# A change to a kernel

A Trainium2 kernel in Tile for eight cores. Each change is traced through the code before it is run; then its result is given, and at the end why.

## The inputs

From the reference program:

~~~python
kernel_name = 'mk_conv_attn_hybrid_d2_conv_nhwc256_r2_b9772a'
~~~

The reference program's inputs, by name, type and shape, before any split over the cores:

~~~text
x: bfloat16 [8, 32, 32, 128]
L0_conv_dw1: bfloat16 [128]
L0_conv_pw1: bfloat16 [128, 128]
L0_conv_b1: bfloat16 [128]
L0_conv_dw2: bfloat16 [128]
L0_conv_pw2: bfloat16 [128, 128]
L0_conv_b2: bfloat16 [128]
L0_conv_gamma: bfloat16 [1]
L1_attn_W_in: bfloat16 [584, 128]
L1_attn_conv_w: bfloat16 [320, 4]
L1_attn_conv_b: bfloat16 [320]
L1_attn_dt_bias: bfloat16 [8]
L1_attn_A_log: bfloat16 [8]
L1_attn_Dp: bfloat16 [8]
L1_attn_gnorm_w: bfloat16 [256]
L1_attn_norm_w: bfloat16 [128]
L1_attn_W_out: bfloat16 [128, 256]
L1_ffn_router_w: bfloat16 [8, 128]
L1_ffn_w1: bfloat16 [8, 341, 128]
L1_ffn_w2: bfloat16 [8, 128, 341]
L1_ffn_w3: bfloat16 [8, 341, 128]
~~~

## The kernel

This version passes the check below.

~~~python
from concourse import mybir
BF = mybir.dt.bfloat16
F32 = mybir.dt.float32
U32 = mybir.dt.uint32
ACT = mybir.ActivationFunctionType
ALU = mybir.AluOpType
AX = mybir.AxisListType
P = 128
NB = 8
E, H = 8, 341
HC = 3
EPS_F32 = 1.1920928955078125e-07
ND = 2
POOL_DTRI = (7,)
NPE = 3
def input_shard_spec():
    return {"x": (("core_a", "core_b", "hbm"), None, None, None)}
def kernel(tc, ins, outs):
    nc = tc.nc
    V, S, G, T, Y = nc.vector, nc.scalar, nc.gpsimd, nc.tensor, nc.sync
    out = outs[0]
    with (
        tc.sbuf_pool(name="sb", bufs=1) as sb,
        tc.sbuf_pool(name="wk", bufs=2) as wk,
    ):
        def load(name, shape, ap, eng=Y):
            t = sb.tile(shape, BF, name=name)
            eng.dma_start(out=t[:], in_=ap)
            return t
        def col(ap):
            return ap.rearrange("(p o) -> p o", o=1)
        def row_bc(ap, n):
            return ap.rearrange("(o n) -> o n", o=1).broadcast_to([P, n])
        warm = sb.tile([P, 512], BF, name="warm")
        V.memset(warm[:], 0.0)
        ident = sb.tile([P, P], BF, name="ident")
        G.memset(ident[:], 0.0)
        G.affine_select(out=ident[:], in_=ident[:], compare_op=ALU.not_equal, fill=1.0, base=0,
                        pattern=[[-1, P]], channel_multiplier=1)
        X = sb.tile([P, NB, P], BF, name="X")
        xv = ins["x"].rearrange("o h w c -> (o h w) c").rearrange("(f p b) c -> f p b c", f=2, p=P)
        Y.dma_start(out=X[:, 0:4, :], in_=xv[0])
        pw1 = load("pw1", [P, P], ins["L0_conv_pw1"][:, :], S)
        dw1 = load("dw1", [P, 1], col(ins["L0_conv_dw1"]), S)
        Y.dma_start(out=X[:, 4:8, :], in_=xv[1])
        b1 = load("b1", [P, 1], col(ins["L0_conv_b1"]), Y)
        pw2 = load("pw2", [P, P], ins["L0_conv_pw2"][:, :], Y)
        dw2 = load("dw2", [P, 1], col(ins["L0_conv_dw2"]), Y)
        S.preload_act_table_set("natural_log_exp_and_others")
        wp = sb.tile([P, 18, P], BF, name="wp")
        G.memset(wp[:, 2, :], 0.0)
        G.memset(wp[64:128, 5:15:3, :], 0.0)
        G.memset(wp[:, 17, :], 0.0)
        win = sb.tile([P, 2, P], BF, name="win")
        Y.dma_start(out=win[:], in_=ins["L1_attn_W_in"][256:512, :].rearrange("(j p) c -> p j c", p=P))
        Y.dma_start(out=wp[0:72, 2, :], in_=ins["L1_attn_W_in"][512:584, :])
        convw = sb.tile([P, 3, 4], BF, name="convw")
        Y.dma_start(out=convw[:, 0:2, :], in_=ins["L1_attn_conv_w"][0:256, :].rearrange("(j p) k -> p j k", p=P))
        Y.dma_start(out=convw[0:64, 2, :], in_=ins["L1_attn_conv_w"][256:320, :])
        Y.dma_start(out=wp[:, 0:2, :], in_=ins["L1_attn_W_in"][0:256, :].rearrange("(j p) c -> p j c", p=P))
        b2r = load("b2r", [P, P], row_bc(ins["L0_conv_b2"], P))
        gam = load("gam", [P, 1], row_bc(ins["L0_conv_gamma"], 1))
        normw = load("normw", [P, 1], col(ins["L1_attn_norm_w"]))
        wout = load("wout", [P, 256], ins["L1_attn_W_out"][:, :], Y)
        gnr = load("gnr", [P, 256], row_bc(ins["L1_attn_gnorm_w"], 256), Y)
        Y.dma_start(out=wp[0:8, 17, :], in_=ins["L1_ffn_router_w"][:, :])
        convbr = sb.tile([P, 320], BF, name="convbr")
        G.memset(convbr[:], 0.0)
        Y.dma_start(out=convbr[0:1, :], in_=ins["L1_attn_conv_b"].rearrange("(o n) -> o n", o=1))
        dtb = load("dtb", [P, 8], row_bc(ins["L1_attn_dt_bias"], 8), Y)
        alog = load("alog", [P, 8], row_bc(ins["L1_attn_A_log"], 8), Y)
        dpr = load("dpr", [P, 8], row_bc(ins["L1_attn_Dp"], 8), Y)
        wnat = sb.tile([P, 3, E * HC * P], BF, name="wnat", tag="wnat")
        w1n, w3n = (wnat[:, i, :].rearrange("p (e j n) -> p e j n", e=E, j=HC) for i in range(2))
        w2n = wnat[:, 2, :].rearrange("p (e h) -> p e h", e=E)
        onesr = sb.tile([P, P], BF, name="onesr")
        G.memset(onesr[:], 1.0)
        onesc = sb.tile([P, 1], BF, name="onesc")
        G.memset(onesc[:], 1.0)
        mhalf = sb.tile([P, NB], F32, name="mhalf")
        G.memset(mhalf[:], -0.5)
        b1f = sb.tile([P, 1], F32, name="b1f")
        w1s = sb.tile([P, P], BF, name="w1s")
        t = sb.tile([P, NB, P], F32, name="t")
        xnT = sb.tile([P, 3 + NB * P], BF, name="xnT")
        G.memset(xnT[:, 0:3], 0.0)
        base = sb.tile([P, NB, P], F32, name="base")
        t2 = sb.tile([P, NB, P], F32, name="t2")
        with (
            tc.psum_pool(name="psA", bufs=3, reuse_waits="tile") as psA,
tc.psum_pool(name="psB", bufs=1, reuse_waits="tile") as psB,
            tc.psum_pool(name="psY", bufs=1, reuse_waits="tile") as psY,
        ):
            def bankA(name, dtype=F32):
                return psA.tile([P, 1024 if dtype == F32 else 2048], dtype, name=name, tag="A")
            def bankB(name, dtype=F32):
                return psB.tile([P, 512 if dtype == F32 else 1024], dtype, name=name, tag="B")
            def bankY(name, dtype=F32):
                return psY.tile([P, 512 if dtype == F32 else 1024], dtype, name=name, tag="Y")
            xT = sb.tile([P, NB * P], BF, name="xT", tag="xT")
            qT = sb.tile([P, NB * P], BF, name="qT")
            Vt = sb.tile([P, NB, P], BF, name="Vt")
            xb = sb.tile([P, NB, P], F32, name="xb", tag="xb")
            b2g = sb.tile([P, P], F32, name="b2g")
            w2s = sb.tile([P, P], BF, name="w2s")
            ENG = mybir.EngineType
            manual = {ENG.PE, ENG.Activation, ENG.DVE, ENG.SP}
            with tc.manual_schedule(engines=manual):
                def keepwarm(out, n):
                    T.matmul(out=out[:, 0:n], lhsT=warm[:, 0:P], rhs=warm[:, 0:n], start=True, stop=True,
                             skip_group_check=True)
                pts, pqs = [], []
                pd = bankA("pd")
                for _ in range(5):
                    keepwarm(pd, 512)
                for hf in range(2):
                    pts.append((bankB, bankY)[hf]("pxT", BF))
                    for b in range(4):
                        T.transpose(out=pts[hf][:, b * P:(b + 1) * P], in_=X[:, hf * 4 + b, :], identity=ident[:])
                V.tensor_scalar(out=w1s[:], in0=pw1[:], scalar1=dw1[:], scalar2=None, op0=ALU.mult)
                for hf in range(2):
                    hs = slice(hf * 512, (hf + 1) * 512)
                    V.tensor_copy(out=xT[:, hs], in_=pts[hf][:, 0:512])
                    if hf == 0:
                        V.tensor_copy(out=b1f[:], in_=b1[:])
                    pq = bankA("pq")
                    T.matmul(out=pq[:, 0:512], lhsT=w1s[:], rhs=xT[:, hs], start=True, stop=True)
                    keepwarm(pq[:, 512:1024], 512)
                    S.activation(out=qT[:, hs], in_=pq[:, 0:512], func=ACT.Identity, bias=b1f[:])
                V.tensor_scalar(out=w2s[:], in0=pw2[:], scalar1=dw2[:], scalar2=None, op0=ALU.mult)
            for j in range(3):
                n, src = (P, win[:, j, :]) if j < 2 else (64, wp[0:64, 2, :])
                G.tensor_tensor(out=wp[0:n, 3 + j:15:3, :], in0=src.unsqueeze(1).broadcast_to([n, 4, P]),
                                in1=convw[0:n, j, :].unsqueeze(2).broadcast_to([n, 4, P]), op=ALU.mult)
            normwf = sb.tile([P, 1], F32, name="normwf")
            G.tensor_copy(out=normwf[:], in_=normw[:])
            G.tensor_scalar(out=b2g[:], in0=b2r[:], scalar1=gam[:], scalar2=None, op0=ALU.mult)
            for hf in range(2):
                G.tensor_tensor(out=xb[:, hf * 4:hf * 4 + 4, :], in0=X[:, hf * 4:hf * 4 + 4, :],
                                in1=b2g[:].unsqueeze(1).broadcast_to([P, 4, P]), op=ALU.add)
            G.tensor_tensor(out=wp[:, 15:17, :].rearrange("p j n -> p (j n)"), in0=wout[:], in1=gnr[:], op=ALU.mult)
            negm = sb.tile([P, NB], F32, name="negm")
            rsum = sb.tile([P, NB], F32, name="rsum")
            rs = sb.tile([P, NB], F32, name="rs")
            stats = sb.tile([P, NB, 6], F32, name="stats")
            mv = sb.tile([P, NB, 2], F32, name="mv")
            sc = sb.tile([P, 2, 2, 4], F32, name="sc")
            sn = sb.tile([P, 2, 3, 4], F32, name="sn")
            xn = sb.tile([P, NB, P], BF, name="xn")
            PTs, pbs = {}, {}
            last, lastS = [None], [None]
            pS, turn = {}, [0]
            def scores(b):
                pS[b] = bankA("pS")
                for hf in range(2):
                    T.matmul(out=pS[b][:, hf * 512:(hf + 1) * 512], lhsT=qT[:, b * P:(b + 1) * P],
                             rhs=qT[:, hf * 512:(hf + 1) * 512], start=True, stop=True)
            def soft(b):
                ps = pS[b]
                V.tensor_reduce(out=negm[:, b:b + 1], in_=ps[:], axis=AX.X, op=ALU.max, negate=True)
                pb = wk.tile([P, NB * P], BF, name="pb", tag="pbd", bufs=4)
                S.activation(out=pb[:], in_=ps[:], func=ACT.Exp, bias=negm[:, b:b + 1], accum_out=rsum[:, b:b + 1])
                PT = wk.tile([P, NB, P], BF, name="PT", tag="PT", bufs=6)
                PTs[b] = PT
                if b < 6:
                    last[0] = Y.dma_start_transpose(out=PT[:], in_=pb[:])
                else:
                    pbs[b] = pb
            def pe_transpose(b):
                pp = bankA("ppt", BF)
                for j in range(NB):
                    T.transpose(out=pp[:, j * P:(j + 1) * P], in_=pbs[b][:, j * P:(j + 1) * P], identity=ident[:])
                S.activation(out=PTs[b][:].rearrange("p j n -> p (j n)"), in_=pp[:, 0:1024], func=ACT.Copy)
            def values():
                for hf in range(2):
                    pv = (bankB, bankY)[hf]("pv")
                    for b in range(4):
                        T.matmul(out=pv[:, b * P:(b + 1) * P], lhsT=xT[:, (hf * 4 + b) * P:(hf * 4 + b + 1) * P],
                                 rhs=w2s[:], start=True, stop=True)
                    S.activation(out=Vt[:, hf * 4:hf * 4 + 4, :], in_=pv[:].rearrange("p (b c) -> p b c", c=P),
                                 func=ACT.Copy)
            def attend(b):
                po = (bankB, bankY)[turn[0] % 2]("po")
                turn[0] += 1
                for j in range(NB):
                    T.matmul(out=po[:, 0:P], lhsT=PTs[b][:, j, :], rhs=Vt[:, j, :], start=(j == 0),
                             stop=(j == NB - 1))
                keepwarm(po[:, P:512], 384)
                if b % 4 == 0:
                    sl = slice(b, b + 4)
                    V.reciprocal(out=rs[:, sl], in_=rsum[:, sl])
                    V.tensor_scalar(out=rs[:, sl], in0=rs[:, sl], scalar1=gam[:], scalar2=None, op0=ALU.mult)
                V.scalar_tensor_tensor(out=t[:, b, :], in0=po[:, 0:P], scalar=rs[:, b:b + 1], in1=xb[:, b, :],
                                       op0=ALU.mult, op1=ALU.add)
                V.bn_stats(out=stats[:, b, :], in_=t[:, b, :])
                V.bn_aggr(out=mv[:, b, :], in_=stats[:, b, :])
            pxs = {}
            def norm1(hf):
                sl = slice(hf * 4, hf * 4 + 4)
                mean, var = mv[:, sl, 0], mv[:, sl, 1]
                V.tensor_scalar(out=sc[:, hf, 0, :], in0=var, scalar1=1e-5, scalar2=None, op0=ALU.add)
                V.tensor_scalar(out=sc[:, hf, 1, :], in0=var, scalar1=1.0 + EPS_F32, scalar2=EPS_F32 * 1e-5,
                                op0=ALU.mult, op1=ALU.add)
                scf = sc[:, hf, :, :].rearrange("p k b -> p (k b)")
                S.activation(out=scf, in_=scf, func=ACT.Ln)
                S.activation(out=scf, in_=scf, func=ACT.Exp, scale=-0.5)
                for k in (1, 0):
                    G.tensor_tensor(out=sn[:, hf, k, :], in0=mean, in1=sc[:, hf, k, :], op=ALU.mult)
                    G.tensor_scalar(out=sn[:, hf, k, :], in0=sn[:, hf, k, :], scalar1=-1.0, scalar2=None, op0=ALU.mult)
                    if k == 1:
                        for b in range(4):
                            bi = hf * 4 + b
                            if b % 2:
                                S.activation(out=xn[:, bi, :], in_=t[:, bi, :], func=ACT.Identity,
                                             scale=sc[:, hf, 1, b:b + 1], bias=sn[:, hf, 1, b:b + 1])
                            else:
                                G.tensor_scalar(out=xn[:, bi, :], in0=t[:, bi, :], scalar1=mv[:, bi, 0:1],
                                                scalar2=sc[:, hf, 1, b:b + 1], op0=ALU.subtract, op1=ALU.mult)
                G.tensor_scalar(out=sn[:, hf, 2, :], in0=sc[:, hf, 0, :], scalar1=1.0, scalar2=None, op0=ALU.add)
                for b in range(4):
                    bi = hf * 4 + b
                    G.tensor_scalar(out=base[:, bi, :], in0=t[:, bi, :], scalar1=sn[:, hf, 2, b:b + 1],
                                    scalar2=sn[:, hf, 0, b:b + 1], op0=ALU.mult, op1=ALU.add)
            def norm1_t(hf):
                pxs[hf] = bankA("pxn", BF)
                for b in (1, 0, 3, 2):
                    T.transpose(out=pxs[hf][:, b * P:(b + 1) * P], in_=xn[:, hf * 4 + b, :], identity=ident[:])
            def norm1_e(hf):
                S.activation(out=xnT[:, 3 + hf * 512:3 + (hf + 1) * 512].rearrange("c (p b) -> c b p", b=4),
                             in_=pxs[hf][:, 0:512].rearrange("c (b p) -> c b p", b=4), func=ACT.Copy, scale=normwf[:])
            triLE = sb.tile([P, P], BF, name="triLE")
            G.memset(triLE[:], 1.0)
            G.affine_select(out=triLE[:], in_=triLE[:], compare_op=ALU.is_ge, fill=0.0, base=0,
                            pattern=[[1, P]], channel_multiplier=-1)
            triGT = sb.tile([P, P], BF, name="triGT")
            G.memset(triGT[:], 1.0)
            G.affine_select(out=triGT[:], in_=triGT[:], compare_op=ALU.is_gt, fill=0.0, base=0,
                            pattern=[[-1, P]], channel_multiplier=1)
            tri8 = sb.tile([P, P, 8], BF, name="tri8")
            G.tensor_copy(out=tri8[:], in_=triLE[:].unsqueeze(2).broadcast_to([P, P, 8]))
            iota8 = sb.tile([P, 8], F32, name="iota8")
            G.iota(iota8[:], pattern=[[1, 8]], base=0, channel_multiplier=0, allow_small_or_imprecise_dtypes=True)
            sel8 = sb.tile([8, E, P], BF, name="sel8")
            G.memset(sel8[:], 0.0)
            G.affine_select(out=sel8[:], in_=sel8[:], compare_op=ALU.not_equal, fill=1.0, base=0,
                            pattern=[[-1, E], [0, P]], channel_multiplier=1)
            WT = sb.tile([P, 18, P], BF, name="WT")
            wz, woT, rT = WT[:, 0:2, :].rearrange("p j n -> p (j n)"), WT[:, 15:17, :], WT[:, 17, 0:8]
            wdt = WT[:, 2, 64:72]
            wx = [WT[:, 3 + 3 * k:6 + 3 * k, :].rearrange("p j n -> p (j n)")[:, 0:320] for k in range(4)]
            aneg = sb.tile([P, 8], F32, name="aneg")
            with tc.manual_schedule(engines=manual):
                values()
                scores(0)
                scores(1)
                scores(2)
                S.activation(out=aneg[:], in_=alog[:], func=ACT.Exp)
                for b in range(NB):
                    soft(b)
                    if b == 5:
                        Y.dma_start_transpose(out=WT[:, 0:15, :], in_=wp[:, 0:15, :].rearrange("p j n -> p (j n)"))
                        last[0] = Y.dma_start_transpose(out=WT[:, 15:18, :],
                                                        in_=wp[:, 15:18, :].rearrange("p j n -> p (j n)"))
                    if b + 3 < NB:
                        pw = bankB("pw")
                        keepwarm(pw, 512)
                        scores(b + 3)
            w1T = sb.tile([P, E * HC, P], BF, name="w1T")
            w3T = sb.tile([P, E * HC, P], BF, name="w3T")
            w2T = sb.tile([P, E * HC, P], BF, name="w2T")
            G.memset(w1n[64:128, :, 2, :], 0.0)
            G.memset(w3n[64:128, :, 2, :], 0.0)
            G.memset(w2n[:, :, H:HC * P], 0.0)
            with tc.issue_after(last[0].ins):
                for wn, key in ((w1n, "L1_ffn_w1"), (w3n, "L1_ffn_w3")):
                    for hc in range(2):
                        Y.dma_start(out=wn[:, :, hc, :],
                                    in_=ins[key][:, hc * P:(hc + 1) * P, :].rearrange("e p c -> p e c"))
                    Y.dma_start(out=wn[0:85, :, 2, :], in_=ins[key][:, 256:341, :].rearrange("e p c -> p e c"))
                Y.dma_start(out=w2n[:, :, 0:H], in_=ins["L1_ffn_w2"].rearrange("e c h -> c e h"))
                for i, wT in enumerate((w1T, w3T, w2T)):
                    Y.dma_start_transpose(out=wT[:], in_=wnat[:, i, :])
            def xblk(b, k):
                return xnT[:, b * P + k:b * P + k + P]
            G.tensor_scalar(out=aneg[:], in0=aneg[:], scalar1=-1.0, scalar2=None, op0=ALU.mult)
            dtr = sb.tile([P, NB, 8], F32, name="dtr")
            dta = sb.tile([P, NB, 8], F32, name="dta")
            dt = sb.tile([P, NB, 8], F32, name="dt")
            dA = sb.tile([P, NB, 8], BF, name="dA")
            wdec = sb.tile([P, NB, 8], F32, name="wdec")
            dArep = sb.tile([P, NB, 8, 32], BF, name="dArep")
            EMs = [sb.tile([P, 4, 8, P], BF, name=f"EM{i}", tag=f"big{i}") for i in range(2)]
            expa = sb.tile([P, 2, NB, P], BF, name="expa")
            def decay1(hf):
                sl = slice(hf * 4, hf * 4 + 4)
                pdt = bankB("pdt")
                for b in range(4):
                    T.matmul(out=pdt[:, b * 8:b * 8 + 8], lhsT=xblk(hf * 4 + b, 3), rhs=wdt, start=True, stop=True)
                V.tensor_tensor(out=dtr[:, sl, :], in0=pdt[:, 0:32].rearrange("p (b h) -> p b h", h=8),
                                in1=dtb[:].unsqueeze(1).broadcast_to([P, 4, 8]), op=ALU.add)
                V.scalar_tensor_tensor(out=dta[:, sl, :], in0=dtr[:, sl, :], scalar=-1.0, in1=dtr[:, sl, :],
                                       op0=ALU.mult, op1=ALU.max)
                S.activation(out=dta[:, sl, :], in_=dta[:, sl, :], func=ACT.Exp, scale=-1.0)
                S.activation(out=dta[:, sl, :], in_=dta[:, sl, :], func=ACT.Ln, bias=1.0)
            def decay1b(hf):
                sl = slice(hf * 4, hf * 4 + 4)
                V.scalar_tensor_tensor(out=dt[:, sl, :], in0=dtr[:, sl, :], scalar=0.0, in1=dta[:, sl, :], op0=ALU.max,
                                       op1=ALU.add)
                V.tensor_tensor(out=dA[:, sl, :], in0=dt[:, sl, :], in1=aneg[:].unsqueeze(1).broadcast_to([P, 4, 8]),
                                op=ALU.mult)
                G.tensor_copy(out=dArep[:, sl], in_=dA[:, sl, :].unsqueeze(3).broadcast_to([P, 4, 8, 32]))
            def decay1c(hf):
                sl = slice(hf * 4, hf * 4 + 4)
                pwd = bankB("pwd")
                T.matmul(out=pwd[:, 0:32], lhsT=triGT[:], rhs=dA[:, sl, :].rearrange("p b h -> p (b h)"), start=True,
                         stop=True)
                lastS[0] = S.activation(out=wdec[:, sl, :].rearrange("p b h -> p (b h)"), in_=pwd[:, 0:32],
                                        func=ACT.Exp)
                V.tensor_tensor(out=wdec[:, sl, :], in0=wdec[:, sl, :], in1=dt[:, sl, :], op=ALU.mult)
            def decay2(c):
                dtri = wk.tile([P, P, 8], BF, name="dtri", tag="pbd", bufs=4)
                (G if c in POOL_DTRI else V).tensor_tensor(out=dtri[:], in0=tri8[:], op=ALU.mult,
                                                           in1=dA[:, c, :].unsqueeze(1).broadcast_to([P, P, 8]))
                pa = bankA("pa")
                df = dtri[:].rearrange("p l h -> p (l h)")
                for k in range(2):
                    T.matmul(out=pa[:, k * 512:(k + 1) * 512], lhsT=triGT[:], rhs=df[:, k * 512:(k + 1) * 512],
                             start=True, stop=True)
                S.activation(out=EMs[c // 4][:, c % 4, :, :], in_=pa[:].rearrange("p (l h) -> p h l", h=8),
                             func=ACT.Exp)
            def decay3(hf):
                pa = bankA("pea")
                for g in range(2):
                    for c4 in range(4):
                        c = hf * 4 + c4
                        T.matmul(out=pa[:, g * 512 + c4 * P:g * 512 + (c4 + 1) * P],
                                 lhsT=dArep[:, c, g * 4:g * 4 + 4, :].rearrange("p h n -> p (h n)"), rhs=triLE[:],
                                 start=True, stop=True)
                lastS[0] = S.activation(out=expa[:, :, hf * 4:hf * 4 + 4, :],
                                        in_=pa[:].rearrange("p (g c l) -> p g c l", g=2, c=4), func=ACT.Exp)
            BT = sb.tile([32, NB * P], BF, name="BT")
            CT = sb.tile([P, NB * P], BF, name="CT")
            xsB = sb.tile([P, NB, 320], BF, name="xsB")
            szT = sb.tile([P, 2, NB * P], BF, name="szT")
            xC4 = sb.tile([P, NB, 4, 32], BF, name="xC4")
            pcs = {}
            def conv(bp):
                pc = bankA("pcv")
                for q in range(2):
                    b = bp * 2 + q
                    o = pc[:, q * 512:q * 512 + 320]
                    T.matmul(out=o, lhsT=onesr[:], rhs=convbr[:], start=True, stop=False)
                    for k in range(4):
                        T.matmul(out=o, lhsT=xblk(b, k), rhs=wx[k], start=False, stop=(k == 3))
                pcs[bp] = pc
            def conv_act(bp):
                S.activation(out=xsB[:, bp * 2:bp * 2 + 2, :],
                             in_=pcs[bp][:].rearrange("p (q n) -> p q n", q=2)[:, :, 0:320], func=ACT.Silu)
            def bct(hf):
                sl, hs = slice(hf * 4, hf * 4 + 4), slice(hf * 512, (hf + 1) * 512)
                G.tensor_copy(out=xC4[:, sl], in_=xsB[:, sl, 288:320].unsqueeze(2).broadcast_to([P, 4, 4, 32]))
                pt = bankB("pbc", BF)
                for b in range(4):
                    T.transpose(out=pt[0:32, 512 + b * P:512 + (b + 1) * P], in_=xsB[:, hf * 4 + b, 256:288],
                                identity=ident[:])
                for b in range(4):
                    T.transpose(out=pt[:, b * P:(b + 1) * P],
                                in_=xC4[:, hf * 4 + b, :, :].rearrange("p r n -> p (r n)"), identity=ident[:])
                V.tensor_copy(out=BT[:, hs], in_=pt[0:32, 512:1024])
                V.tensor_copy(out=CT[:, hs], in_=pt[:, 0:512])
            def zgate(hf):
                pz = bankA("pz")
                for g in range(2):
                    T.matmul(out=pz[:, g * 512:(g + 1) * 512], lhsT=wz[:, g * P:(g + 1) * P],
                             rhs=xnT[:, 3 + hf * 512:3 + (hf + 1) * 512], start=True, stop=True)
                lastS[0] = S.activation(out=szT[:, :, hf * 512:(hf + 1) * 512],
                                        in_=pz[:].rearrange("p (g l) -> p g l", g=2), func=ACT.Silu)
            GT = sb.tile([P, NB, P], BF, name="GT")
            CS = sb.tile([P, 2, NB * P], BF, name="CS")
            xdt = sb.tile([P, NB, 256], BF, name="xdt")
            xsD = sb.tile([P, NB, 256], BF, name="xsD")
            BW = sb.tile([P, NB, 256], BF, name="BW")
            Hst = sb.tile([P, NB, 2, P], BF, name="Hst")
            psS = []
            def hp(ap):
                return ap.rearrange("p (h n) -> p h n", n=32)
            def skip(c):
                G.tensor_tensor(out=hp(xsD[:, c, :]), in0=hp(xsB[:, c, 0:256]),
                                in1=dpr[:].unsqueeze(2).broadcast_to([P, 8, 32]), op=ALU.mult)
            def weigh(c):
                if c < NB - 1:
                    G.tensor_tensor(out=hp(BW[:, c, :]), in0=xsB[:, c, 256:288].unsqueeze(1).broadcast_to([P, 8, 32]),
                                    in1=wdec[:, c, :].unsqueeze(2).broadcast_to([P, 8, 32]), op=ALU.mult)
                V.tensor_tensor(out=hp(xdt[:, c, :]), in0=hp(xsB[:, c, 0:256]),
                                in1=dt[:, c, :].unsqueeze(2).broadcast_to([P, 8, 32]), op=ALU.mult)
            def clear_states():
                psS.append(psY.tile([P, 2, 2, P], F32, name="psS", tag="Y"))
                T.matmul(out=psS[0][:].rearrange("p a g n -> p (a g n)"), lhsT=warm[:, 0:P], rhs=warm[:], start=True,
                         stop=True, skip_group_check=True)
            def state(c):
                p = psS[0][:, c % 2]
                for h in range(8):
                    r = (h % 4) * 32
                    T.matmul(out=p[r:r + 32, h // 4, r:r + 32], lhsT=BW[:, c, h * 32:(h + 1) * 32],
                             rhs=xsB[:, c, h * 32:(h + 1) * 32], start=True, stop=True, tile_position=(0, r),
                             skip_group_check=True)
                if c == 0:
                    V.tensor_copy(out=Hst[:, 1], in_=p)
                else:
                    for g in range(2):
                        V.scalar_tensor_tensor(out=Hst[:, c + 1, g, :], in0=Hst[:, c, g, :],
                                               scalar=expa[:, g, c, P - 1:P], in1=p[:, g, :], op0=ALU.mult,
                                               op1=ALU.add)
            def gmat(hf):
                pg = bankB("pg")
                for c4 in range(4):
                    c = hf * 4 + c4
                    T.matmul(out=pg[:, c4 * P:(c4 + 1) * P], lhsT=BT[:, c * P:(c + 1) * P],
                             rhs=CT[0:32, c * P:(c + 1) * P], start=True, stop=True)
                V.tensor_tensor(out=GT[:, hf * 4:hf * 4 + 4, :], in0=pg[:].rearrange("p (c l) -> p c l", c=4),
                                in1=triLE[:].unsqueeze(1).broadcast_to([P, 4, P]), op=ALU.mult)
            def cs(hf):
                hs = slice(hf * 512, (hf + 1) * 512)
                V.tensor_tensor(out=CS[:, :, hs],
                                in0=expa[:, :, hf * 4:hf * 4 + 4, :].rearrange("p g c l -> p g (c l)"),
                                in1=CT[:, hs].unsqueeze(1).broadcast_to([P, 2, 512]), op=ALU.mult)
            def emg(c):
                V.tensor_tensor(out=EMs[c // 4][:, c % 4], in0=EMs[c // 4][:, c % 4],
                                in1=GT[:, c, :].unsqueeze(1).broadcast_to([P, 8, P]), op=ALU.mult)
            gT = sb.tile([P, 2, NB * P], BF, name="gT", tag="xb")
            sq = sb.tile([P, 2, NB * P], BF, name="sq")
            ssq = sb.tile([P, NB], F32, name="ssq")
            stats2 = sb.tile([P, NB, 6], F32, name="stats2")
            mv2 = sb.tile([P, NB, 2], F32, name="mv2")
            sc2 = sb.tile([P, 2, NB], F32, name="sc2")
            u2 = sb.tile([P, NB, P], BF, name="u2")
            u2T = sb.tile([P, NB * P], BF, name="u2T", tag="xT")
            def ymat(hf):
                py = bankA("py")
                hs = slice(hf * 512, (hf + 1) * 512)
                for g in range(2):
                    for c4 in range(4):
                        c = hf * 4 + c4
                        o = py[:, g * 512 + c4 * P:g * 512 + (c4 + 1) * P]
                        for h4 in range(4):
                            h = g * 4 + h4
                            T.matmul(out=o[h4 * 32:(h4 + 1) * 32, :], lhsT=xdt[:, c, h * 32:(h + 1) * 32],
                                     rhs=EMs[hf][:, c4, h, :], start=True, stop=False, tile_position=(0, h4 * 32),
                                     skip_group_check=True)
                        if c > 0:
                            T.matmul(out=o, lhsT=Hst[:, c, g, :], rhs=CS[:, g, c * P:(c + 1) * P], start=False,
                                     stop=False, skip_group_check=True)
                        T.matmul(out=o, lhsT=xsD[:, c, g * P:(g + 1) * P], rhs=ident[:], start=False, stop=True,
                                 skip_group_check=True)
                    V.tensor_tensor(out=gT[:, g, hs], in0=py[:, g * 512:(g + 1) * 512], in1=szT[:, g, hs],
                                    op=ALU.mult)
                    S.activation(out=sq[:, g, hs], in_=gT[:, g, hs], func=ACT.Square)
            def rsqrt(hf, v):
                if hf == 0:
                    S.activation(out=v, in_=v, func=ACT.Ln)
                    lastS[0] = S.activation(out=v, in_=v, func=ACT.Exp, scale=-0.5)
                else:
                    G.tensor_tensor(out=v, in0=v, in1=mhalf[:, 0:4], op=ALU.pow)
            def oproj(hf):
                hs = slice(hf * 512, (hf + 1) * 512)
                pop = bankA("pop")
                po, pss = pop[:, 0:512], pop[:, 512:1024]
                for b in range(4):
                    for g in range(2):
                        T.matmul(out=po[:, b * P:(b + 1) * P],
                                 lhsT=gT[:, g, hs].rearrange("e (p b) -> e b p", b=4)[:, b, :], rhs=woT[:, g, :],
                                 start=(g == 0), stop=(g == 1))
                for b in range(4):
                    for g in range(2):
                        T.matmul(out=pss[:, b:b + 1], lhsT=sq[:, g, hs].rearrange("e (p b) -> e b p", b=4)[:, b, :],
                                 rhs=onesc[:], start=(g == 0), stop=(g == 1))
                sl = slice(hf * 4, hf * 4 + 4)
                V.tensor_scalar(out=ssq[:, sl], in0=pss[:, 0:4], scalar1=1.0 / 256, scalar2=1e-5, op0=ALU.mult,
                                op1=ALU.add)
                rsqrt(hf, ssq[:, sl])
                for b in range(4):
                    c = hf * 4 + b
                    V.scalar_tensor_tensor(out=t2[:, c, :], in0=po[:, b * P:(b + 1) * P], scalar=ssq[:, c:c + 1],
                                           in1=base[:, c, :], op0=ALU.mult, op1=ALU.add)
                    V.bn_stats(out=stats2[:, c, :], in_=t2[:, c, :])
                    V.bn_aggr(out=mv2[:, c, :], in_=stats2[:, c, :])
                V.tensor_scalar(out=sc2[:, 0, sl], in0=mv2[:, sl, 1], scalar1=1e-5, scalar2=None, op0=ALU.add)
                rsqrt(hf, sc2[:, 0, sl])
                V.scalar_tensor_tensor(out=sc2[:, 1, sl], in0=mv2[:, sl, 0], scalar=-1.0, in1=sc2[:, 0, sl],
                                       op0=ALU.mult, op1=ALU.mult)
            def oproj_b(hf):
                hs = slice(hf * 512, (hf + 1) * 512)
                pu = bankB("pu", BF)
                for b in range(4):
                    c = hf * 4 + b
                    if b % 2:
                        S.activation(out=u2[:, c, :], in_=t2[:, c, :], func=ACT.Identity, scale=sc2[:, 0, c:c + 1],
                                     bias=sc2[:, 1, c:c + 1])
                    else:
                        V.tensor_scalar(out=u2[:, c, :], in0=t2[:, c, :], scalar1=sc2[:, 0, c:c + 1],
                                        scalar2=sc2[:, 1, c:c + 1], op0=ALU.mult, op1=ALU.add)
                    T.transpose(out=pu[:, b * P:(b + 1) * P], in_=u2[:, c, :], identity=ident[:])
                V.tensor_copy(out=u2T[:, hs], in_=pu[:, 0:512])
            lg = sb.tile([P, NB, 8], F32, name="lg")
            mx = sb.tile([P, NB, 8], F32, name="mx")
            mi = sb.tile([P, NB, 8], U32, name="mi")
            mif = sb.tile([P, NB, 2], F32, name="mif")
            ex = sb.tile([P, NB, 8], F32, name="ex")
            de = sb.tile([P, NB, 8], F32, name="de")
            zz = sb.tile([P, 2, NB], F32, name="zz")
            oh = sb.tile([P, 2, NB, 8], F32, name="oh")
            gts = sb.tile([P, NB, 8], BF, name="gts")
            gtT = sb.tile([8, NB * P], BF, name="gtT")
            gbt = sb.tile([P, 3, E * HC * P], BF, name="gbt", tag="wnat")
            gbc = gbt[:].rearrange("p i n -> p (i n)")[:, 0:E * NB * P].rearrange("p (e n) -> p e n", e=E)
            xg = sb.tile([P, E, NB * P], BF, name="xg")
            gbe = sb.tile([P, ND, 512], BF, name="gbe")
            gdram = nc.dram_tensor("gdram", [8, NB * P], BF)
            def router(hf):
                sl = slice(hf * 4, hf * 4 + 4)
                hs = slice(hf * 512, (hf + 1) * 512)
                pl = bankB("pl")
                for b in range(4):
                    c = hf * 4 + b
                    T.matmul(out=pl[:, b * 8:b * 8 + 8], lhsT=u2T[:, c * P:(c + 1) * P], rhs=rT, start=True,
                             stop=True)
                V.tensor_copy(out=lg[:, sl, :].rearrange("p b e -> p (b e)"), in_=pl[:, 0:32])
                for b in range(4):
                    V.max(out=mx[:, hf * 4 + b, :], in_=lg[:, hf * 4 + b, :])
                V.tensor_tensor(out=de[:, sl, :], in0=mx[:, sl, :], in1=mx[:, sl, 0:1].broadcast_to([P, 4, 8]),
                                op=ALU.subtract)
                S.activation(out=de[:, sl, :], in_=de[:, sl, :], func=ACT.Tanh, scale=0.5)
                for b in range(4):
                    V.max_index(out=mi[:, hf * 4 + b, :], in_max=mx[:, hf * 4 + b, :], in_values=lg[:, hf * 4 + b, :])
                V.tensor_copy(out=mif[:, sl, :], in_=mi[:, sl, 0:2])
                V.tensor_scalar(out=ex[:, sl, :], in0=de[:, sl, :], scalar1=-1.0, scalar2=1.0, op0=ALU.mult,
                                op1=ALU.add)
                for k in range(2):
                    V.tensor_tensor(out=oh[:, k, sl, :], in0=iota8[:].unsqueeze(1).broadcast_to([P, 4, 8]),
                                    in1=mif[:, sl, k:k + 1].broadcast_to([P, 4, 8]), op=ALU.is_equal)
                V.reciprocal(out=ex[:, sl, :], in_=ex[:, sl, :])
                V.scalar_tensor_tensor(out=ex[:, sl, :], in0=de[:, sl, :], scalar=1.0, in1=ex[:, sl, :], op0=ALU.add,
                                       op1=ALU.mult)
                V.tensor_reduce(out=zz[:, 0, sl], in_=ex[:, sl, :], axis=AX.X, op=ALU.add)
                V.tensor_tensor(out=zz[:, 1, sl], in0=ex[:, sl, 0], in1=ex[:, sl, 1], op=ALU.add)
                for k in range(2):
                    V.tensor_tensor(out=oh[:, k, sl, :], in0=oh[:, k, sl, :],
                                    in1=ex[:, sl, k:k + 1].broadcast_to([P, 4, 8]), op=ALU.mult)
                V.scalar_tensor_tensor(out=zz[:, 0, sl], in0=zz[:, 0, sl], scalar=1e-9, in1=zz[:, 1, sl],
                                       op0=ALU.mult, op1=ALU.add)
                V.tensor_tensor(out=oh[:, 0, sl, :], in0=oh[:, 0, sl, :], in1=oh[:, 1, sl, :], op=ALU.add)
                V.reciprocal(out=zz[:, 0, sl], in_=zz[:, 0, sl])
                V.tensor_tensor(out=gts[:, sl, :], in0=oh[:, 0, sl, :],
                                in1=zz[:, 0, sl].unsqueeze(2).broadcast_to([P, 4, 8]), op=ALU.mult)
            def router_b(hf):
                hs = slice(hf * 512, (hf + 1) * 512)
                pg = bankB("pgt", BF)
                for b in range(4):
                    c = hf * 4 + b
                    T.transpose(out=pg[0:8, b * P:(b + 1) * P], in_=gts[:, c, :], identity=ident[:])
                V.tensor_copy(out=gtT[:, hs], in_=pg[0:8, 0:512])
                e0 = NPE if hf == 0 else 0
                Y.dma_start(out=gdram[:, hs], in_=gtT[:, hs])
                for ea, eb in ((e0, (e0 + E) // 2), ((e0 + E) // 2, E)):
                    Y.dma_start(out=gbc[:, ea:eb, hs],
                                in_=gdram[ea:eb, hs].unsqueeze(0).broadcast_to([P, eb - ea, 512]))
            def router_c(hf):
                hs = slice(hf * 512, (hf + 1) * 512)
                e0 = NPE if hf == 0 else 0
                for e in range(e0):
                    pgb = bankB("pgb")
                    T.matmul(out=pgb[:], lhsT=sel8[:, e, :], rhs=gtT[:, hs], start=True, stop=True)
                    if e < ND:
                        S.activation(out=gbe[:, e, :], in_=pgb[:], func=ACT.Copy)
                    else:
                        V.tensor_tensor(out=xg[:, e, hs], in0=u2T[:, hs], in1=pgb[:], op=ALU.mult)
                for e in range(e0, E):
                    G.tensor_tensor(out=xg[:, e, hs], in0=u2T[:, hs], in1=gbc[:, e, hs], op=ALU.mult)
            PIECES = [(0, 4), (4, 2), (6, 2)]
            ov = out.rearrange("r h w c -> r (h w) c").rearrange("r (f p b) c -> p r f b c", f=2, p=P)
            raw, yps = {}, {}
            def up(pi, j):
                b0, nb = PIECES[pi]
                n = nb * P
                m = 512 // n
                hs = slice(b0 * P, b0 * P + n)
                late = pi == 0 and j // HC < ND
                ph = bankA("ph")
                for q in range(m):
                    T.matmul(out=ph[:, q * n:(q + 1) * n], lhsT=w1T[:, j + q, :], rhs=u2T[:, hs], start=True, stop=True,
                             skip_group_check=True)
                for q in range(m):
                    T.matmul(out=ph[:, 512 + q * n:512 + (q + 1) * n], lhsT=w3T[:, j + q, :],
                             rhs=u2T[:, hs] if late else xg[:, (j + q) // HC, hs], start=True, stop=True,
                             skip_group_check=True)
                a = wk.tile([P, 512], BF, name="a", bufs=4)
                S.activation(out=a[:], in_=ph[:, 0:512], func=ACT.Silu)
                hh = wk.tile([P, 512], BF, name="hr" if late else "hh", tag="PT" if late else "hh",
                             bufs=ND * HC if late else 4)
                V.tensor_tensor(out=hh[:], in0=ph[:, 512:1024], in1=a[:], op=ALU.mult)
                raw[pi, j] = hh
            def down(pi, j):
                b0, nb = PIECES[pi]
                n = nb * P
                m = 512 // n
                if j == 0:
                    yps[pi] = bankY("yp")
                yp, hh = yps[pi], raw[pi, j]
                if pi == 0 and j // HC < ND:
                    hr, hh = hh, wk.tile([P, 512], BF, name="hh", tag="hh", bufs=4)
                    V.tensor_tensor(out=hh[:], in0=hr[:], in1=gbe[:, j // HC, :], op=ALU.mult)
                for q in range(m):
                    for b in range(nb):
                        T.matmul(out=yp[:, b * P:(b + 1) * P], lhsT=hh[:, q * n + b * P:q * n + (b + 1) * P],
                                 rhs=w2T[:, j + q, :], start=(j + q == 0 and b == 0), stop=(j + q == E * HC - 1),
                                 skip_group_check=True)
            def finish(pi):
                b0, nb = PIECES[pi]
                n = nb * P
                mine = sb.tile([P, n], BF, name=f"mine{pi}")
                V.tensor_tensor(out=mine[:], in0=yps[pi][:, 0:n],
                                in1=t2[:, b0:b0 + nb, :].rearrange("p b c -> p (b c)"), op=ALU.add)
                ev = sb.tile([P, 8, n], BF, name=f"every{pi}", tag=("big0", "big1", "xb")[pi])
                with tc.collective(replica_groups=[list(range(8))], shared_outs=[ev[:]], sems=1) as cc:
                    (recv,) = cc.sems
                    cc.remote_dma_broadcast_einops(ev[:], mine[:], remote_sem=recv, repeat="R p f -> S p R f")
                    cc.wait_inc(recv, 16, acquire=[ev[:]])
                for r in range(0, 8, 4):
                    Y.dma_start(out=ov[:, r:r + 4, b0 // 4, b0 % 4:b0 % 4 + nb, :],
                                in_=ev[:, r:r + 4, :].rearrange("p r (b c) -> p r b c", c=P))
            def after(ins):
                return tc.issue_after(ins.ins)
            with tc.manual_schedule(engines={ENG.PE, ENG.Activation, ENG.DVE}):
                attend(0)
                attend(1)
                pe_transpose(6)
                attend(2)
                attend(3)
                pe_transpose(7)
                norm1(0)
                attend(4)
                attend(6)
                norm1_t(0)
                norm1_e(0)
                attend(5)
                attend(7)
                norm1(1)
                decay1(0)
                norm1_t(1)
                norm1_e(1)
                decay1b(0)
            decay1c(0)
            decay2(0)
            decay1(1)
            decay1b(1)
            decay1c(1)
            for c in range(1, 4):
                decay2(c)
            decay3(0)
            anchor = lastS[0]
            with after(anchor):
                conv(0)
                conv_act(0)
                conv(1)
                conv_act(1)
                zgate(0)
                bct(0)
                for c in range(4):
                    skip(c)
                for c in range(3):
                    weigh(c)
                gmat(0)
                clear_states()
                conv(2)
                conv_act(2)
                conv(3)
                conv_act(3)
                zgate(1)
            anchor = lastS[0]
            with after(anchor):
                S.preload_act_table_set("natural_log_exp_and_others")
                decay2(4)
                cs(0)
                for c in range(3):
                    state(c)
                for c in range(4):
                    emg(c)
                weigh(3)
                for c in range(5, 8):
                    decay2(c)
                decay3(1)
                bct(1)
                for c in range(4, 8):
                    skip(c)
                gmat(1)
                ymat(0)
                oproj(0)
                anchor = lastS[0]
                oproj_b(0)
                cs(1)
                for c in range(3, 7):
                    if c > 3:
                        weigh(c)
                    state(c)
                for c in range(4, 8):
                    emg(c)
                weigh(7)
                ymat(1)
            with after(anchor):
                S.preload_act_table_set("silu_and_others")
                router(0)
                for j in range(ND * HC):
                    up(0, j)
                router_b(0)
                router_c(0)
                oproj(1)
                oproj_b(1)
                router(1)
                router_b(1)
                router_c(1)
                for j in range(ND * HC):
                    down(0, j)
                for j in range(ND * HC, 24):
                    up(0, j)
                    down(0, j)
                finish(0)
                for pi in (1, 2):
                    for j in range(0, 24, 2):
                        up(pi, j)
                        down(pi, j)
                    finish(pi)
~~~

## The check

Each version is built for the chip and then run in the instruction-level simulator with its race detector on. The run must end, and the outputs must be finite and agree with the reference within bounds. A version can fail by a data race, a semaphore race, a deadlock, NaN or inf, wrong values, a read of memory that it has not written, or a refusal by the build. The simulator fills memory that was never written with NaN and refuses most reads of bytes that still belong to an earlier tile. Tile gives a tile its slot at its first write; tiles of one tag take their slots in the order in which the code first writes them, while other ready work may be reordered; a deadlock over slots is found when the kernel is built.

## Change 1, to the kernel above

~~~diff
--- before.py
+++ after.py
@@ -186,13 +186,15 @@
                     T.matmul(out=po[:, 0:P], lhsT=PTs[b][:, j, :], rhs=Vt[:, j, :], start=(j == 0),
                              stop=(j == NB - 1))
                 keepwarm(po[:, P:512], 384)
-                if b % 4 == 0:
-                    sl = slice(b, b + 4)
-                    V.reciprocal(out=rs[:, sl], in_=rsum[:, sl])
-                    V.tensor_scalar(out=rs[:, sl], in0=rs[:, sl], scalar1=gam[:], scalar2=None, op0=ALU.mult)
                 V.scalar_tensor_tensor(out=t[:, b, :], in0=po[:, 0:P], scalar=rs[:, b:b + 1], in1=xb[:, b, :],
                                        op0=ALU.mult, op1=ALU.add)
+            def rsums(hf):
+                sl = slice(hf * 4, hf * 4 + 4)
+                V.reciprocal(out=rs[:, sl], in_=rsum[:, sl])
+                V.tensor_scalar(out=rs[:, sl], in0=rs[:, sl], scalar1=gam[:], scalar2=None, op0=ALU.mult)
+            def tstat(b):
                 V.bn_stats(out=stats[:, b, :], in_=t[:, b, :])
+            def taggr(b):
                 V.bn_aggr(out=mv[:, b, :], in_=stats[:, b, :])
             pxs = {}
             def norm1(hf):
@@ -204,18 +206,21 @@
                 scf = sc[:, hf, :, :].rearrange("p k b -> p (k b)")
                 S.activation(out=scf, in_=scf, func=ACT.Ln)
                 S.activation(out=scf, in_=scf, func=ACT.Exp, scale=-0.5)
-                for k in (1, 0):
-                    G.tensor_tensor(out=sn[:, hf, k, :], in0=mean, in1=sc[:, hf, k, :], op=ALU.mult)
-                    G.tensor_scalar(out=sn[:, hf, k, :], in0=sn[:, hf, k, :], scalar1=-1.0, scalar2=None, op0=ALU.mult)
-                    if k == 1:
-                        for b in range(4):
-                            bi = hf * 4 + b
-                            if b % 2:
-                                S.activation(out=xn[:, bi, :], in_=t[:, bi, :], func=ACT.Identity,
-                                             scale=sc[:, hf, 1, b:b + 1], bias=sn[:, hf, 1, b:b + 1])
-                            else:
-                                G.tensor_scalar(out=xn[:, bi, :], in0=t[:, bi, :], scalar1=mv[:, bi, 0:1],
-                                                scalar2=sc[:, hf, 1, b:b + 1], op0=ALU.subtract, op1=ALU.mult)
+            def norm1_x(hf):
+                sl = slice(hf * 4, hf * 4 + 4)
+                mean = mv[:, sl, 0]
+                V.scalar_tensor_tensor(out=sn[:, hf, 1, :], in0=mean, scalar=-1.0, in1=sc[:, hf, 1, :], op0=ALU.mult,
+                                       op1=ALU.mult)
+                for b in range(4):
+                    bi = hf * 4 + b
+                    if b % 2:
+                        S.activation(out=xn[:, bi, :], in_=t[:, bi, :], func=ACT.Identity,
+                                     scale=sc[:, hf, 1, b:b + 1], bias=sn[:, hf, 1, b:b + 1])
+                    else:
+                        V.tensor_scalar(out=xn[:, bi, :], in0=t[:, bi, :], scalar1=sc[:, hf, 1, b:b + 1],
+                                        scalar2=sn[:, hf, 1, b:b + 1], op0=ALU.mult, op1=ALU.add)
+                G.tensor_tensor(out=sn[:, hf, 0, :], in0=mean, in1=sc[:, hf, 0, :], op=ALU.mult)
+                G.tensor_scalar(out=sn[:, hf, 0, :], in0=sn[:, hf, 0, :], scalar1=-1.0, scalar2=None, op0=ALU.mult)
                 G.tensor_scalar(out=sn[:, hf, 2, :], in0=sc[:, hf, 0, :], scalar1=1.0, scalar2=None, op0=ALU.add)
                 for b in range(4):
                     bi = hf * 4 + b
@@ -254,7 +259,6 @@
                 scores(0)
                 scores(1)
                 scores(2)
-                S.activation(out=aneg[:], in_=alog[:], func=ACT.Exp)
                 for b in range(NB):
                     soft(b)
                     if b == 5:
@@ -436,12 +440,12 @@
             u2 = sb.tile([P, NB, P], BF, name="u2")
             u2T = sb.tile([P, NB * P], BF, name="u2T", tag="xT")
             def ymat(hf):
-                py = bankA("py")
                 hs = slice(hf * 512, (hf + 1) * 512)
                 for g in range(2):
+                    py = bankA("py")
                     for c4 in range(4):
                         c = hf * 4 + c4
-                        o = py[:, g * 512 + c4 * P:g * 512 + (c4 + 1) * P]
+                        o = py[:, c4 * P:(c4 + 1) * P]
                         for h4 in range(4):
                             h = g * 4 + h4
                             T.matmul(out=o[h4 * 32:(h4 + 1) * 32, :], lhsT=xdt[:, c, h * 32:(h + 1) * 32],
@@ -452,7 +456,7 @@
                                      stop=False, skip_group_check=True)
                         T.matmul(out=o, lhsT=xsD[:, c, g * P:(g + 1) * P], rhs=ident[:], start=False, stop=True,
                                  skip_group_check=True)
-                    V.tensor_tensor(out=gT[:, g, hs], in0=py[:, g * 512:(g + 1) * 512], in1=szT[:, g, hs],
+                    V.tensor_tensor(out=gT[:, g, hs], in0=py[:, 0:512], in1=szT[:, g, hs],
                                     op=ALU.mult)
                     S.activation(out=sq[:, g, hs], in_=gT[:, g, hs], func=ACT.Square)
             def rsqrt(hf, v):
@@ -631,24 +635,43 @@
             def after(ins):
                 return tc.issue_after(ins.ins)
             with tc.manual_schedule(engines={ENG.PE, ENG.Activation, ENG.DVE}):
+                rsums(0)
                 attend(0)
                 attend(1)
+                tstat(0)
                 pe_transpose(6)
                 attend(2)
+                taggr(0)
+                tstat(1)
                 attend(3)
+                taggr(1)
+                tstat(2)
+                rsums(1)
+                tstat(3)
+                taggr(2)
+                taggr(3)
                 pe_transpose(7)
                 norm1(0)
+                S.activation(out=aneg[:], in_=alog[:], func=ACT.Exp)
                 attend(4)
                 attend(6)
+                norm1_x(0)
+                attend(5)
+                attend(7)
                 norm1_t(0)
                 norm1_e(0)
-                attend(5)
-                attend(7)
+                tstat(4)
+                tstat(6)
+                tstat(5)
+                tstat(7)
+                for b in (4, 6, 5, 7):
+                    taggr(b)
                 norm1(1)
+                norm1_x(1)
                 decay1(0)
                 norm1_t(1)
+                decay1b(0)
                 norm1_e(1)
-                decay1b(0)
             decay1c(0)
             decay2(0)
             decay1(1)
@@ -663,16 +686,16 @@
                 conv_act(0)
                 conv(1)
                 conv_act(1)
+                conv(2)
+                conv_act(2)
+                bct(0)
                 zgate(0)
-                bct(0)
+                gmat(0)
+                clear_states()
+                for c in range(3):
+                    weigh(c)
                 for c in range(4):
                     skip(c)
-                for c in range(3):
-                    weigh(c)
-                gmat(0)
-                clear_states()
-                conv(2)
-                conv_act(2)
                 conv(3)
                 conv_act(3)
                 zgate(1)
@@ -683,18 +706,18 @@
                 cs(0)
                 for c in range(3):
                     state(c)
+                weigh(3)
                 for c in range(4):
                     emg(c)
-                weigh(3)
                 for c in range(5, 8):
                     decay2(c)
+                ymat(0)
                 decay3(1)
+                oproj(0)
                 bct(1)
                 for c in range(4, 8):
                     skip(c)
                 gmat(1)
-                ymat(0)
-                oproj(0)
                 anchor = lastS[0]
                 oproj_b(0)
                 cs(1)
~~~

### Trace

1. The hunks, in order.
 - Hunk 1: `attend` loses its `rs` block and its `bn_stats`/`bn_aggr`. These become `rsums(hf)`, `tstat(b)` and `taggr(b)`, touching `rs`, `rsum`, `stats` and `mv`.
 - Hunk 2: the tail of `norm1` becomes `norm1_x(hf)`. `sn[:, hf, 1, :]` and the even-`b` `xn` rows move from Pool to DVE.
 - Hunk 3: `S.activation(out=aneg[:], in_=alog[:], func=ACT.Exp)` leaves the scores block.
 - Hunks 4 and 5: `ymat` takes one `bankA("py")` per `g` and indexes columns 0 to 511 of it.
 - Hunk 6: the attend/norm block is reordered, the new helpers are called, and the `aneg` Exp is placed after `norm1(0)`.
 - Hunk 7: `conv(2)`, `bct(0)`, `zgate(0)`, `gmat(0)`, `weigh` and `skip` are reordered.
 - Hunk 8: `weigh(3)`, `ymat(0)`, `decay3(1)`, `oproj(0)` and `bct(1)` are reordered.

2. `rsums`: is every `rs` column written before `attend` reads it? `rsums(0)` writes columns 0 to 3 and comes before `attend(0)`. `rsums(1)` writes 4 to 7 and comes before `attend(4)`. Their source `rsum` comes from `accum_out=rsum[:, b:b + 1]` in `soft(b)` for all eight `b`, in the earlier block. Closed by `rsums(1)` standing before `norm1(0)`.

3. `tstat`/`taggr`: `tstat(0)` follows `attend(0)`, which writes `t[:, 0, :]`. The first half runs tstat 0, taggr 0, tstat 1, taggr 1, tstat 2, tstat 3, taggr 2, taggr 3, then `norm1(0)`. Every `mv` column 0 to 3 is therefore written before `var` is read. For the second half, tstat 4, 6, 5, 7 follow all four attends, and the loop `for b in (4, 6, 5, 7)` precedes `norm1(1)`. The same-engine read-after-write pairs need a wait, since by the Trainium skill's VectorE page the DRAIN does not make such reads safe. Tile emits those waits from its access history, also under the fixed order.

4. `norm1_x(0)` reads `sc[:, 0, 1, :]`, which `norm1(0)` leaves as an Ln followed by an Exp on Activation. Both are issued before `attend(4)`. Operands: the `scalar_tensor_tensor` has `in0=mean` (stride 2, SBUF), an immediate and an SBUF tensor, all from partition 0. The even `xn` rows are t·sc + sn with sn = −mean·sc, which equals the former (t − mean)·sc. `sn[:, hf, 0, :]` and `sn[:, hf, 2, :]` stay on Pool and feed `base`. All of these are legal and the value is the same. `norm1` still binds an unused `mean`, which is harmless.

5. Does the fixed order of the reordered block make a cycle?
 - DVE: STT for attends 4 and 6, then `norm1_x(0)`, then STT for attends 5 and 7. `norm1_x(0)` waits only on Activation's Exp.
 - PE: attends 4, 6, 5, 7, then `norm1_t(0)`, which waits for `xn` rows 0 to 3 from DVE and Activation issued earlier.
 - Activation: Ln, Exp, the `aneg` Exp, two Identity ops, then `norm1_e(0)`.
 - End: `decay1(0)` on PE reads `xnT` columns 3 to 514, written by `norm1_e(0)`. `norm1_t(1)` then waits on `norm1_x(1)`. `decay1b(0)` on DVE waits on Activation's Ln in `decay1(0)`, which is issued before `norm1_e(1)`.
 Banks: `po` alternates B, Y over 0,1,2,3,4,6,5,7, and each is drained by its own STT. Tag A holds `ppt`, `ppt`, `pxn`, `pxn` against three slots, each with its reader issued in time. No cycle is found among these.

6. The moved `aneg` activation: which lines touch `aneg`, in code order after the change?
 - `aneg = sb.tile([P, 8], F32, name="aneg")`, which writes nothing.
 - `G.tensor_scalar(out=aneg[:], in0=aneg[:], scalar1=-1.0, scalar2=None, op0=ALU.mult)`, just after `xblk`. No hunk touches this line, and it stands at function-body level, so it is traced when reached.
 - `S.activation(out=aneg[:], in_=alog[:], func=ACT.Exp)`, now in the last manual block after `norm1(0)`.
 - `decay1b(hf)`, which reads `in1=aneg[:].unsqueeze(1)...`.
 Formerly the Exp stood in the scores block, above the `G.tensor_scalar`. Now the negation is traced first.

7. Could the scheduler still run the Exp before the negation? Dependencies come from the access history in the order in which the code issues accesses. The Pool instruction writes `aneg` and is recorded first, so the later Activation write has a write-after-write dependency on it. The Exp must wait for Pool. Reordering of ready work cannot reverse that pair.

8. Does anything else write `aneg` before the negation? The tile is `bufs=1` under its own name, with no memset and no DMA. `alog` is loaded by DMA, but into `alog`. So all 128 × 8 elements of `in0=aneg[:]` are unwritten when Pool reads them. The tile receives its slot by this same instruction's write, and its input bytes belong to no earlier write of the tile. The read is of never-written memory, on every schedule.

9. What would follow if the read were tolerated? The Exp overwrites the NaN, leaving `aneg` = +exp(A_log) with no negation afterwards. `dA` = dt·aneg would be positive, and the decays `EMs`, `expa` and `wdec` would grow instead of shrink. The outputs would then be wrong or overflow. That comes later than the read.

10. `ymat`: `py` per `g`, width 1024 fp32 = two banks, with matmuls only in columns 0 to 511. The reader is `py[:, 0:512]`, so the unwritten second bank is never read. Per `hf` two tag-A slots are taken instead of one, and each is released by the DVE multiply. The `start`/`stop` flags and tile positions are unchanged within one bank. Closed by `in0=py[:, 0:512]`.

11. The conv section: `bct(0)` needs `xsB` blocks 0 to 3, written by `conv_act(0)` and `conv_act(1)`, both before it. `gmat(0)` needs `BT` and `CT` from `bct(0)`, which precedes it. `weigh(0..2)` needs `wdec` and `dt`, finished before the anchor. `state` follows `clear_states`. Closed.

12. The last reorder: `ymat(0)` reads `xdt` 0 to 3 (`weigh(3)` is before it), `EMs[0]` after emg 0 to 3, `Hst` 1 to 3 after state 0 to 2, `CS` from `cs(0)`, and `xsD` from skip 0 to 3. `decay3(1)` comes before `oproj(0)`, so `anchor` is now the Exp of `rsqrt(0, ...)`, as it was. `state(3)` still follows `decay3(1)`. Closed.

13. Weighing: one fault is found, certain on every schedule. The Pool negation of `aneg` reads the tile before any instruction writes it, because its Exp now stands later in the code. It would be met ahead of the wrong sign of `dA`. The forecast is a read of unwritten memory. NaN on the way and finite wrong values are only its possible consequences.

Verdict before the run: it reads memory that it has not written, or goes out of bounds (chance of passing: 3 in 100).

### Result

The version read memory that it had not written, or went out of bounds.

~~~text
concourse.bass_interp.WorkerFailure: Worker process crashed during simulation: 1 (exit code 1), 2 (exit code 1), 3 (exit code 1), 4 (exit code 1), 5 (exit code 1), 6 (exit code 1), 7 (exit code 1), 8 (exit code 1)
Worker 1 raised RuntimeError: Attempt to read data for sbuf tensor aneg_246 (id: 57) accessed memory that's uninitialized
(The other workers' errors are in this exception's `raised`, and on stderr.)
~~~

## Trying a fix

Step 8 found this: worker 1's message names sbuf tensor aneg_246 (id: 57), the tile `aneg` that the Pool negation reads before any write. A repair can put the negation after the moved Exp and before `decay1b(0)`; placing it beside the Exp keeps the change's move.

~~~diff
--- before.py
+++ after.py
@@ -287,5 +287,4 @@
             def xblk(b, k):
                 return xnT[:, b * P + k:b * P + k + P]
-            G.tensor_scalar(out=aneg[:], in0=aneg[:], scalar1=-1.0, scalar2=None, op0=ALU.mult)
             dtr = sb.tile([P, NB, 8], F32, name="dtr")
             dta = sb.tile([P, NB, 8], F32, name="dta")
@@ -654,4 +653,5 @@
                 norm1(0)
                 S.activation(out=aneg[:], in_=alog[:], func=ACT.Exp)
+                G.tensor_scalar(out=aneg[:], in0=aneg[:], scalar1=-1.0, scalar2=None, op0=ALU.mult)
                 attend(4)
                 attend(6)
~~~

The Exp now writes all of `aneg` before Pool negates it, and both `decay1b` calls read the negated value. The new edge runs from Activation to Pool to DVE; the Exp waits on nothing later, so it closes no cycle, and no tile or bank is added. What remains is a second fault in the reordered attend, conv or `ymat` sections, hidden by the early crash. None was found there, so a pass is likely. Chance of passing: 88 in 100.

The patched version passed the check.

The pass confirms that a negation traced after the Exp closes the refused read, and that the reordered attend, conv and `ymat` sections hold together in the simulator; no chip run was made. The patch cures the fault and gives up no part of the change. The negation stays on Pool, and `decay1b` reads -exp(A_log) again. Any place after the Exp and before `decay1b(0)` would serve as well. No run tested a hunk alone.

## Why change 1 failed

Tile takes its dependencies from the order in which the code makes the accesses, so an in-place line needs the line that first fills its tile to stand above it. Before the change the Exp in the scores block stood above the negation, which therefore waited for it. A chip would be harmed too, as the code settles: the Exp overwrites whatever the early negation made, `aneg` stays positive, and `dA` has the wrong sign.

The trace in hindsight. Steps 6 to 8 decided it, and they hold: the order of the `aneg` lines, the write-after-write pair, and the absence of any earlier writer. Step 4 says that the even `xn` rows keep the same value. That holds in exact arithmetic only: in fp32, t·sc + sn with a rounded sn can round differently from (t − mean)·sc. The patched version passed with the new form, within the check's bounds.

The result settles that the read is refused, as step 8 held. Step 9, on what would follow, was not run. The patched version keeps the reordered attend block, `ymat` and conv section, and its pass agrees with the closings of steps 2 to 5 and 10 to 12 in the simulator.

To carry over. When an instruction that first fills a tile is moved later in Tile code, list every access to that tile between the old and new places, in-place updates on other engines included, since dependencies follow code order.
